# A change to a kernel

A Trainium2 kernel in raw Bass for eight cores. Each change is traced through the code before it is run; then its result is given, and at the end why.

## The inputs

The reference program's inputs, by name, type and shape, before any split over the cores:

~~~text
L0_attn_x: float32 [2, 2048, 256]
L0_attn_Wq: float32 [256, 256]
L0_attn_bq: float32 [256]
L0_attn_Wk: float32 [256, 256]
L0_attn_bk: float32 [256]
L0_attn_Wv: float32 [256, 256]
L0_attn_bv: float32 [256]
L0_attn_Wo: float32 [256, 256]
L0_attn_bo: float32 [256]
L0_attn_W_cross: float32 [16, 16, 16]
L0_attn_shift_weights: float32 [16, 8]
L0_attn_gate: float32 [16]
L0_ffn_w1_w: float32 [1024, 256]
L0_ffn_w1_s: float32 [1024]
L0_ffn_w2_w: float32 [1024, 256]
L0_ffn_w2_s: float32 [1024]
L0_ffn_h1_w: float32 [1024, 1024]
L0_ffn_h1_s: float32 [1024]
L0_ffn_h2_w: float32 [1024, 1024]
L0_ffn_h2_s: float32 [1024]
L0_ffn_w3_w: float32 [256, 1024]
L0_ffn_w3_s: float32 [256]
L0_c: float32 [2, 256]
L0_wmod: float32 [256, 1536]
L1_attn_w_in: float32 [256, 768]
L1_attn_b_in: float32 [768]
L1_attn_sf_w: float32 [768, 3]
L1_attn_sf_b: float32 [768]
L1_attn_f_w1: float32 [3, 64]
L1_attn_f_b1: float32 [64]
L1_attn_freq1: float32 [64]
L1_attn_f_w2: float32 [64, 64]
L1_attn_f_b2: float32 [64]
L1_attn_freq2: float32 [64]
L1_attn_f_w3: float32 [64, 64]
L1_attn_f_b3: float32 [64]
L1_attn_freq3: float32 [64]
L1_attn_f_wout: float32 [64, 256]
L1_attn_filt_bias: float32 [256]
L1_attn_w_out: float32 [256, 256]
L1_attn_b_out: float32 [256]
L1_ffn_wqkv: float32 [2, 256, 1536]
L1_ffn_q_scale: float32 [2, 64]
L1_ffn_k_scale: float32 [2, 64]
L1_ffn_wo: float32 [2, 512, 256]
L1_ffn_ln_g: float32 [2, 256]
L1_ffn_ln_b: float32 [2, 256]
L1_ffn_w1: float32 [2, 256, 1364]
L1_ffn_b1: float32 [2, 1364]
L1_ffn_w2: float32 [2, 682, 256]
L1_ffn_b2: float32 [2, 256]
L1_c: float32 [2, 256]
L1_wmod: float32 [256, 1536]
~~~

## The kernel

This version passes the check below. Parts that the changes do not touch are left out, as marked.

~~~python
import itertools
from contextlib import ExitStack
import numpy as np
import concourse.bass as bass
from concourse import mybir
from concourse.alu_op_type import AluOpType as ALU
F32 = mybir.dt.float32
F32R = mybir.dt.float32r
BF16 = mybir.dt.bfloat16
ACT = mybir.ActivationFunctionType
AX_X = mybir.AxisListType.X
CORES = 8
NB = 2
SPLIT = CORES // NB
P = 128
D = 256
DC = D // P
S = 2048
# ... lines 19 to 22 left out
BIG = 2.0 ** 100
# ... lines 24 to 61 left out
BELOW, ABOVE = 0, 1
HALF = P // 2
# ... lines 64 to 69 left out
ALL = Tiles(0, 512, 4)
# ... lines 71 to 77 left out
class Core:
    def __init__(self, nc, stack, io):
        self.nc, self.io, self.stack = nc, io, stack
        sb = lambda n, sh, d=F32: stack.enter_context(nc.sbuf_tensor(n, sh, d))
# ... lines 82 to 85 left out
        self.lower2 = sb("lower2", [P, 2, P], BF16)
        self.above2 = sb("above2", [P, 2, P], BF16)
        self.below2 = sb("below2", [P, 2, P], BF16)
        self.mask = sb("mask", [P, 2, P], BF16)
# ... lines 90 to 92 left out
        self.PS = stack.enter_context(nc.psum_tensor("PS", [P, 8, 512], F32))
# ... lines 94 to 102 left out
class Weights:
    def __init__(self, core, stack, tag, arrays):
        self.loaded = core.sem(tag + "loaded")
        self.buf, self.moves = {}, []
        for name, shape, sources in arrays:
            buf = stack.enter_context(core.nc.sbuf_tensor(tag + name, shape, F32))
            self.buf[name] = buf
            self.moves += [(buf[index], src) for index, src in sources]
# ... lines 111 to 120 left out
    for at in cols:
# ... lines 122 to 126 left out
def setup(core, H, weights, wm, wm_in):
    nc, io, mod, PS = core.nc, core.io, core.mod, core.PS
# ... lines 129 to 137 left out
    with ExitStack() as st:
        sb = lambda n, s, d=F32: st.enter_context(nc.sbuf_tensor(n, s, d))
# ... lines 140 to 151 left out
        with nc.Block() as block:
# ... lines 153 to 166 left out
            def _(pool):
# ... lines 168 to 172 left out
                nc.gpsimd.memset(core.lower2[:], 0.0)
                nc.gpsimd.memset(core.above2[:], 0.0)
                nc.gpsimd.memset(core.below2[:], 0.0)
                nc.gpsimd.memset(core.mask[:], 0.0).then_inc(filled, 1)
# ... lines 177 to 180 left out
                nc.gpsimd.affine_select(out=core.lower[:], in_=core.lower[:], compare_op=ALU.not_equal, fill=-BIG,
                                        base=0, pattern=eye, channel_multiplier=1)
                nc.gpsimd.affine_select(out=core.mask[:, BELOW], in_=core.mask[:, BELOW], compare_op=ALU.is_ge, fill=1.0,
                                        base=0, pattern=[[1, P]], channel_multiplier=-1)
                nc.gpsimd.affine_select(out=core.mask[:, ABOVE], in_=core.mask[:, ABOVE], compare_op=ALU.is_ge, fill=1.0,
                                        base=0, pattern=[[-1, P]], channel_multiplier=1).then_inc(picked, 1)
                for tile in range(2):
                    rows = slice(HALF * tile, HALF * (tile + 1))
                    pool.wait_ge(picked, 1 + tile)
                    for part in range(2):
                        nc.gpsimd.affine_select(out=core.lower2[rows, part], in_=core.lower2[rows, part], compare_op=ALU.not_equal,
                                                fill=-BIG, base=HALF * part, pattern=eye, channel_multiplier=1)
                        nc.gpsimd.affine_select(out=core.below2[rows, part], in_=core.below2[rows, part], compare_op=ALU.is_ge,
                                                fill=1.0, base=-HALF * part, pattern=[[1, P]], channel_multiplier=-1)
                        op = nc.gpsimd.affine_select(out=core.above2[rows, part], in_=core.above2[rows, part], compare_op=ALU.is_ge,
                                                     fill=1.0, base=HALF * part, pattern=[[-1, P]], channel_multiplier=1)
# ... lines 197 to 229 left out
            def _(pe):
                def network(layer):
                    wait(pe, sin_s, layer)
                    for k, at in enumerate(halves):
# ... lines 234 to 239 left out
                def tap_sums(c):
                    pe.wait_ge(sin_s, 3)
                    wait(pe, taps_s, 2 * c)
                    for k, at in enumerate(halves):
# ... lines 244 to 265 left out
            def _(dve):
# ... lines 267 to 273 left out
                def argument(layer):
                    dve.wait_ge(net_ps, layer + 1)
                    wait(dve, sin_s, layer)
                    then(nc.vector.tensor_scalar(arg[:], PS[:, NET, 0:HT], bf[:, 2 * layer:2 * layer + 1], bf[:, 2 * layer + 1:2 * layer + 2],
                                                 ALU.add, ALU.mult))
                    then(nc.vector.tensor_scalar(turns[:], arg[:], 1.0 / TWO_PI, ROUND, ALU.mult, ALU.add))
                    then(nc.vector.tensor_scalar(turns[:], turns[:], ROUND, None, ALU.subtract))
                    then(nc.vector.scalar_tensor_tensor(arg[:], turns[:], -PI2_HI, arg[:], ALU.mult, ALU.add))
                    then(nc.vector.scalar_tensor_tensor(arg[:], turns[:], -PI2_LO, arg[:], ALU.mult, ALU.add))
                    then(nc.vector.tensor_scalar(arg[:], arg[:], PI_IN, -PI_IN, ALU.min, ALU.max))
                def decayed(c):
                    for k in range(2):
                        dve.wait_ge(tap_ps, 2 * c + k + 1)
                        at = slice(FRONT + k * HT, FRONT + (k + 1) * HT)
                        nc.vector.tensor_tensor(taps[:, c, at], PS[:, TAPS + k, 0:HT], decay[:, c, k * HT:(k + 1) * HT],
                                                ALU.mult).then_inc(taps_s, 1)
                def norm_modulation():
# ... lines 291 to 293 left out
                    nc.vector.tensor_scalar(mod[:, 0, CA], mod[:, 0, CA], 1.0, None, ALU.add).then_inc(scaled, 1)
# ... lines 295 to 312 left out
class Norm:
    def __init__(self, core, st, tag, n, T, src, dst, scale, bias, ring=4):
        self.core, self.n, self.T, self.src, self.dst, self.scale, self.bias, self.ring = core, n, T, src, dst, scale, bias, ring
        self.mean, self.centred, self.squared, self.var, self.logged, self.rstd, self.normed, self.done = (
            core.sem(f"{tag}_{x}") for x in ("mean", "centred", "squared", "var", "logged", "rstd", "normed", "done"))
        sb = lambda name, sh: st.enter_context(core.nc.sbuf_tensor(f"{tag}_{name}", sh, F32))
# ... lines 319 to 343 left out
    def scale_shift(self, dve, u):
        nc, x = self.core.nc, self.xc[u % 4]
        dve.wait_ge(self.rstd, u + 1)
        for c in range(DC):
            op = nc.vector.tensor_tensor(x[:, c], x[:, c], self.rs[u % 2][:], ALU.mult)
        op.then_inc(self.normed, 1)
        dve.wait_ge(self.normed, u + 1)
        for c in range(DC):
            op = nc.vector.tensor_scalar(self.dst(c, u), x[:, c], self.scale(c), self.bias(c), ALU.mult, ALU.add)
# ... lines 353 to 364 left out
def layernorm(core, tag, n, T, src, dst, scale, bias, ahead, sync_work=None, pool_work=None, vector_work=None):
# ... lines 366 to 405 left out
def products(nc, out, pairs):
    for k, ((l_hi, l_lo), (r_hi, r_lo)) in enumerate(pairs):
# ... lines 408 to 415 left out
NBLK = S // P
QBLK0 = WIN0 // P
T0 = ALL.w
TB = T0 // P
# ... lines 420 to 424 left out
RING = 4
NPT = 3
PAIRS = NBLK // 2
assert AUG <= HALF
# ... lines 429 to 437 left out
class Stacks:
    def __init__(self, core, st):
        sb = lambda n, sh: st.enter_context(core.nc.sbuf_tensor("a0s_" + n, sh, F32R))
        self.core = core
# ... lines 442 to 446 left out
        sb = lambda n, sh: st.enter_context(self.core.nc.sbuf_tensor("a0s_" + n, sh, F32R))
        self.QS += [sb(f"QS{p}", [P, S]) for p in range(1, RING)]
        self.KS += [sb(f"KS{p}", [P, S // 2]) for p in range(1, RING)]
    def load(self, queue, h, half, done, first=0, end=S):
        at, rows = HALF * half, slice(h * HD0, (h + 1) * HD0)
# ... lines 452 to 458 left out
        for copy, part in enumerate((HI, LO, HI)):
            queue.dma_start(spread(ks[at + copy * HD0:at + (copy + 1) * HD0, blocks].bitcast(F32)),
                            by_parity(k[part, rows, first:end])).then_inc(done, 16)
        queue.dma_start(qs[at + 2 * HD0:at + 3 * HD0, first:end].bitcast(F32), q[LO, rows, first:end]).then_inc(done, 16)
    def constants(self, queue, p, half, pad_row, one_rows):
        at = HALF * half
# ... lines 465 to 470 left out
def attn0_project(core, H, VV, W, pad_row, one_rows, stacks):
    nc, io, PS = core.nc, core.io, core.PS
# ... lines 473 to 480 left out
    AT = {item: n for n, item in enumerate(ITEMS)}
# ... lines 482 to 484 left out
    with ExitStack() as st:
        sb = lambda n, sh, d=F32: st.enter_context(nc.sbuf_tensor("a0p_" + n, sh, d))
# ... lines 487 to 491 left out
        Hh, Hl = ([sb(f"H_{x}{b}", [P, DC, T0], F32R) for b in range(2)] for x in ("hi", "lo"))
        Wh, Wl = (sb(f"w_{x}", [P, 3, DC, D], F32R) for x in ("hi", "lo"))
        parts = [sb(f"parts{b}", [P, 2, N_PARTS, DC, T0], F32R) for b in range(2)]
        with nc.Block() as block:
            @block.sync
            def _(sp):
                sp.dma_start(pad[:], io["pad_keys"]).then_inc(pad_in, 16)
                for u in range(ALL.n):
                    for w, x in ((1, KI), (0, QI)):
                        sp.wait_ge(bank_read, AT[u, x] + 1)
                        for part in range(N_PARTS):
                            dst = core.qk_parts[w, part].rearrange("(c p) s -> p c s", p=P)[:, :, ALL.at(u)]
                            sp.dma_start(dst, parts[u % 2][:, w, part].bitcast(F32)).then_inc(parts_out[u % 2], 16)
# ... lines 505 to 510 left out
                    if u + 1 < ALL.n:
                        for half in range(2):
                            stacks.load(sp, 0, half, stacks.first_in[u], u * T0, (u + 1) * T0)
# ... lines 514 to 519 left out
            def _(act):
# ... lines 521 to 530 left out
                for n, (u, x) in enumerate(ITEMS):
# ... lines 532 to 552 left out
            def _(dve):
# ... lines 554 to 557 left out
                for n, (k, w) in enumerate(((KW_, wk), (VW, wv))):
# ... lines 559 to 563 left out
                for c in range(DC):
                    nc.vector.scalar_tensor_tensor(A[:, c], wc[:, c], g[:, c:c + 1], wm[:, c], ALU.mult, ALU.add).then_inc(mixed, 1)
                dve.wait_ge(mixed, 1 + DC)
                nc.vector.tensor_scalar(A[:], A[:], float(HD0) ** -0.5, None, ALU.mult).then_inc(mixed, 1)
                dve.wait_ge(filled, 1)
                for n, (u, x) in enumerate(ITEMS):
                    b = u % 2
                    if x == KI:
# ... lines 572 to 574 left out
                        for c in range(DC):
                            op = nc.vector.scalar_tensor_tensor(parts[b][:, 1, LO, c], bank((u, x), c), bk[:, c:c + 1],
                                                                parts[b][:, 1, HI, c].bitcast(F32), ALU.add, ALU.subtract)
# ... lines 578 to 590 left out
                    else:
                        dve.wait_ge(q_hi, u + 1)
                        for c in range(DC):
                            op = nc.vector.scalar_tensor_tensor(parts[b][:, 0, LO, c], bank((u, x), c), bmix[:, c:c + 1],
                                                                parts[b][:, 0, HI, c].bitcast(F32), ALU.add, ALU.subtract)
                        op.then_inc(bank_read, 1)
            @block.tensor
            def _(pe):
                for n, (u, x) in enumerate(ITEMS):
# ... lines 600 to 625 left out
def attn0_scores(core, VV, pad_row, one_rows, stacks):
    nc, io, PS = core.nc, core.io, core.PS
    names = "neg_clear vu mx_set p1_read neg coarse part m_sb exp_done pv_done o_sb"
    neg_clear, vu, mx_set, p1_read, neg_s, coarse_s, part_s, m_sb, exp_done, pv_done, o_sb = (
        core.sem("a0s_" + n) for n in names.split())
    p1_ps, s_ps = ([core.sem(f"a0s_{n}{half}") for half in range(2)] for n in ("p1_ps", "s_ps"))
    stack_in, rows_in = stacks.stack_in, stacks.rows_in
    m_in = [core.sem(f"a0s_m_in{b}") for b in range(2)]
    o_out = [core.sem(f"a0s_o_out{b}") for b in range(2)]
    N_IN, N_ROWS, N_MAX, N_OUT = 16 * 10, 16 * 6, 16 * 2, 16 * 4
    OB, SB, P1B = 0, 1, 5
    P1_RING = 3
    SUMS_AT = 0, 1
    def width(q, j, half):
        return P * max(0, min(4 * j + 3, (q - half) // 2) - 4 * j + 1)
    def halves(q, j):
        return sorted((half for half in range(2) if width(q, j, half)), key=lambda half: is_diag(q, j, half))
    def is_diag(q, j, half):
        return q % 2 == half and q // 8 == j
    def first_query(m, qc):
        return max(2 * m * P, qc * T0, QBLK0 * P)
    def is_diag2(m, qc):
        return m >= QBLK0 // 2 and first_query(m, qc) == 2 * m * P
    def s_width(m, qc, half):
        return (qc + 1) * T0 - first_query(m, qc) - P * half * is_diag2(m, qc)
    def first_block(g, kt):
        return next(i for i in range(NBLK // 4 + 1) if 4 * i + g >= max(kt, QBLK0))
    S2 = [(h, m, qc) for h in range(NH0) for m in range(PAIRS) for qc in range(4) if (qc + 1) * T0 > 2 * m * P]
    S2_AT = {key: x for x, key in enumerate(S2)}
    def order():
        VECTOR = lambda columns: columns / 0.96 + 150
        SCALAR = lambda columns: columns / 1.2 + 170
        SCORES = lambda columns, diag: columns / 2.2 + 20 + 110 * diag
        VALUES = lambda kt: max(460, sum(T0 - P * first_block(g, kt) for g in range(4)) / 2.33 + 250)
        ISSUE, SEEN, TO_VECTOR, CUT, TURN, TURNED, LEAVE, RELOAD = 30, 100, 200, 1750, 250, 3900, 590, 4000
        VECTOR_SOON, SCALAR_SOON = 1200, 900
        first = [(h, q, j, half) for h in range(NH0) for q in range(QBLK0, NBLK) for j in range(q // 8 + 1) for half in halves(q, j)]
        second = [(*s, half) for s in S2 for half in range(2)]
        third = [(h, kt) for h in range(NH0) for kt in range(NBLK)]
        at, tile, dve, act = 0.0, [0.0, 0.0], 0.0, 0.0
        read, written, freed, summed, left, placed, turns = [], [], [], {}, {}, {}, []
        n1 = n2 = n3 = 0
        out = []
        while n1 < len(first) or n2 < len(second) or n3 < len(third) or turns:
            while len(freed) < len(written) // 2:
                h, m, qc = S2[len(freed)]
                behind = PAIRS * h + m - NPT
                if behind >= 0 and behind not in summed or h and (m, qc) == SUMS_AT and PAIRS * h - 1 not in summed:
                    break
                act = max(act, written[2 * len(freed) + 1] + TO_VECTOR, summed.get(behind, 0))
                act += SCALAR(sum(s_width(m, qc, half) for half in range(2))) + 170 * is_diag2(m, qc)
                freed.append(act)
                if h and (m, qc) == SUMS_AT:
                    left[h - 1] = act = max(act, summed[PAIRS * h - 1] + TO_VECTOR) + LEAVE
            slot = read[len(read) - P1_RING] + SEEN if len(read) >= P1_RING else 0.0
            ready = []
            if turns:
                ready.append((max(at, slot, turns[0][1], *tile), 0, "t"))
            if n1 < len(first):
                h, q, j, half = first[n1]
                begin = max(at, slot, tile[half])
                if h < RING:
                    ready.append((begin, 1 if dve - begin < VECTOR_SOON else 5, "p"))
                elif PAIRS * (h - RING + 1) - 1 in summed:
                    begin = max(begin, summed[PAIRS * (h - RING + 1) - 1] + RELOAD)
                    ready.append((begin, 1 if dve - begin < VECTOR_SOON else 5, "p"))
            if n2 < len(second) and second[n2][0] in placed and n2 // 2 - 2 < len(freed):
                h, m, qc, half = second[n2]
                begin = max(at, placed[h], tile[half], freed[n2 // 2 - 2] + SEEN if n2 >= 4 else 0)
                ready.append((begin, 2 if act - begin < SCALAR_SOON else 4, "s"))
            if n3 < len(third):
                h, kt = third[n3]
                last = S2_AT[h, kt // 2, 3]
                if last < len(freed) and (h == 0 or kt or h - 1 in left):
                    ready.append((max(at, freed[last] + SEEN, left[h - 1] + SEEN if h and not kt else 0, *tile), 3, "o"))
            begin, _, what = min(ready)
            if what == "t":
                h = turns.pop(0)[0]
                tile, at = [begin + TURN] * 2, begin + ISSUE
                dve = max(dve, begin + TURN + TO_VECTOR) + VECTOR(P)
                read.append(dve)
                placed[h] = dve + TURNED
# ... lines 708 to 714 stand in the diff
                n1 += 1
                if n1 == len(first) or first[n1][0] != h:
                    dve += 250
                    turns.append((h, dve + CUT))
            elif what == "s":
                h, m, qc, half = second[n2]
                tile[half], at = begin + SCORES(s_width(m, qc, half), is_diag2(m, qc)), begin + ISSUE
                written.append(tile[half])
                out.append((what, second[n2]))
                n2 += 1
            else:
                h, kt = third[n3]
                tile = [begin + VALUES(kt)] * 2
                at = tile[0] - 50
                if kt % 2:
                    summed[PAIRS * h + kt // 2] = tile[0]
                out.append((what, third[n3]))
                n3 += 1
        return out
    ORDER = order()
    P1 = [key for what, key in ORDER if what in "pt"]
# ... lines 736 to 741 stand in the diff
        stacks.more(st)
        QS, KS = stacks.QS, stacks.KS
        VU = [sb(f"VU{p}", [P, NBLK, HD0 + 1]) for p in range(RING)]
        PT = [sb(f"PT{k}", [P, 2, S]) for k in range(NPT)]
        mx = [sb(f"mx{b}", [P, NBLK, 4]) for b in range(2)]
        neg = [sb(f"neg{b}", [P, NBLK]) for b in range(2)]
        coarse = [sb(f"coarse{b}", [P, NBLK], BF16) for b in range(2)]
# ... lines 749 to 754 stand in the diff
            def _(sp):
                def maxima(h):
                    sp.wait_ge(m_sb, h + 1)
                    for half in range(2):
                        dst = QS[h % RING][HALF * half + STK:HALF * half + AUG, :].bitcast(F32)
                        sp.dma_start(spread(dst), mrow[h % 2][:].bitcast(F32)).then_inc(m_in[h % 2], 16)
                stacks.load(sp, 0, 0, stacks.first_in[ALL.n - 1], S - T0)
                for h in range(1, RING):
                    for half in range(2):
                        stacks.load(sp, h, half, stack_in[h % RING])
                        stacks.constants(sp, h, half, pad_row, one_rows)
                maxima(0)
                for h in range(NH0):
                    if h + 1 < NH0:
                        maxima(h + 1)
                    if h + RING < NH0:
                        sp.wait_ge(pv_done, PAIRS * (h + 1))
                        for half in range(2):
                            stacks.load(sp, h + RING, half, stack_in[h % RING])
                    sp.wait_ge(o_sb, h + 1)
                    for g in range(4):
                        i0 = first_block(g, 0)
                        dst = core.o_dram[h].rearrange("f (i g c) -> g f i c", g=4, c=P)[g]
                        src = O[h % 2][32 * g:32 * g + HD0 + 1, :].rearrange("f (i c) -> f i c", c=P)
                        sp.dma_start(dst[:, i0:], src[:, i0:]).then_inc(o_out[h % 2], 16)
                for b in range(2):
                    sp.wait_ge(o_out[b], N_OUT * NH0 // 2)
            @block.gpsimd
            def _(pool):
                def unpack(h):
                    wait(pool, pv_done, PAIRS * (h - RING + 1))
                    nc.gpsimd.tensor_copy(VU[h % RING][:], VV[:, :, h, :]).then_inc(vu, 1)
                def split(h):
                    b = h % 2
                    pool.wait_ge(neg_s, h + 1)
                    if h >= 2:
                        pool.wait_ge(p1_ps[0], P1_DONE[h - 2,])
                    nc.gpsimd.tensor_copy(coarse[b][:], neg[b][:]).then_inc(coarse_s, 1)
                    pool.wait_ge(coarse_s, h + 1)
                    nc.gpsimd.tensor_copy(mparts[b][:, HI], coarse[b][:]).then_inc(part_s, 1)
                    nc.gpsimd.tensor_tensor(mparts[b][:, LO], neg[b][:], coarse[b][:], ALU.subtract).then_inc(part_s, 1)
                for h in range(RING):
                    unpack(h)
                for h in range(NH0):
                    split(h)
                    if RING <= h + 2 < NH0:
                        unpack(h + 2)
            @block.vector
            def _(dve):
# ... lines 804 to 810 stand in the diff
                    dve.wait_ge(p1_ps[tile_of(key)], P1_DONE[key])
                    if len(key) == 1:
                        wait(dve, m_in[h % 2], N_MAX * (h // 2))
                        nc.vector.tensor_copy(mrow[h % 2][:], ps[0:N_PARTS * NBLK, 0:P]).then_inc(m_sb, 1)
                        dve.wait_ge(m_sb, h + 1)
# ... lines 816 to 823 stand in the diff
                        nc.vector.tensor_reduce(neg[h % 2][:], mx[h % 2][:], AX_X, ALU.max, negate=True).then_inc(neg_s, 1)
                        dve.wait_ge(neg_s, h + 1)
            @block.scalar
            def _(act):
                stacks.load(act, 0, 1, stacks.first_in[ALL.n - 1], S - T0)
                nc.scalar.preload_act_table_set("exp_and_others")
                def sums(h):
                    act.wait_ge(pv_done, PAIRS * (h + 1))
                    wait(act, o_out[h % 2], N_OUT * (h // 2))
                    nc.scalar.copy(O[h % 2][:], PS[:, OB]).then_inc(o_sb, 1)
                for x, (h, m, qc) in enumerate(S2):
                    for half in range(2):
                        act.wait_ge(s_ps[half], x + 1)
                    wait(act, pv_done, PAIRS * h + m - NPT + 1)
                    lo, at, pt = first_query(m, qc), SB + 2 * (x % 2), PT[(PAIRS * h + m) % NPT]
                    if is_diag2(m, qc):
                        nc.scalar.activation(pt[:, 0, lo:(qc + 1) * T0], PS[:, at, lo - qc * T0:T0], ACT.Exp)
                        lo += P
                        nc.scalar.activation(pt[:, 1, lo:(qc + 1) * T0], PS[:, at + 1, lo - qc * T0:T0], ACT.Exp).then_inc(exp_done, 1)
                    else:
                        nc.scalar.activation(pt[:, :, lo:(qc + 1) * T0], PS[:, at:at + 2, lo - qc * T0:T0], ACT.Exp).then_inc(exp_done, 1)
                    if h and (m, qc) == SUMS_AT:
                        sums(h - 1)
                sums(NH0 - 1)
            @block.tensor
            def _(pe):
                tile = lambda half, k: slice(HALF * half, HALF * half + k)
                def pass1(h, q, j, half):
                    key = h, q, j, half
                    slot = P1_AT[key]
                    if key == P1_FIRST[h]:
                        pe.wait_ge(rows_in[h % RING], N_ROWS)
                    if h == 0:
                        if q % TB == 0 or key == P1_FIRST[h]:
                            pe.wait_ge(stacks.first_in[q // TB], N_IN)
# ... lines 859 to 872 stand in the diff
                    pe.wait_ge(part_s, 2 * (h + 1))
                    nc.tensor.transpose(PS[:, P1B + slot % P1_RING, 0:P], mparts[h % 2][:].rearrange("p a q -> p (a q)"),
                                        core.ident[:]).then_inc(p1_ps[0], 1)
                def pass2(h, m, qc, half):
                    x = S2_AT[h, m, qc]
                    if m == 0 and qc == 0 and half == 0:
                        pe.wait_ge(m_in[h % 2], N_MAX * (h // 2 + 1))
                    wait(pe, exp_done, x - 1)
                    diag = is_diag2(m, qc)
                    lo = (qc + 1) * T0 - s_width(m, qc, half)
                    ps = PS[:, SB + 2 * (x % 2) + half, lo - qc * T0:T0]
                    if diag:
                        for part in range(2):
                            nc.tensor.matmul(ps[:, 0:P], core.lower2[tile(half, HALF), part], core.below2[tile(half, HALF), part],
                                             start=(part == 0), stop=True, skip_group_check=True)
                    nc.tensor.matmul(ps, KS[h % RING][tile(half, AUG), m * P:(m + 1) * P],
                                     QS[h % RING][tile(half, AUG), lo:(qc + 1) * T0],
                                     start=not diag, stop=True, skip_group_check=diag).then_inc(s_ps[half], 1)
                def values(h, kt):
                    m, half = divmod(kt, 2)
                    y = PAIRS * h + m
                    if kt == 0:
                        pe.wait_ge(vu, h + 1)
                        wait(pe, o_sb, h)
                    pe.wait_ge(exp_done, S2_AT[h, m, 3] + 1)
                    probs = PT[y % NPT][:, half].rearrange("p (i g c) -> p g i c", g=4, c=P)
                    for g in range(4):
                        i0, ends = first_block(g, kt), 4 * first_block(g, 0) + g
                        if i0 == NBLK // 4:
                            continue
                        mm = nc.tensor.matmul(PS[32 * g:32 * g + HD0 + 1, OB, i0 * P:T0], VU[h % RING][:, kt],
                                              probs[:, g, i0:], start=(kt == 0), stop=(kt >= ends),
                                              skip_group_check=(kt > ends))
                    if half == 1:
                        mm.then_inc(pv_done, 1)
                for what, key in ORDER:
                    {"p": pass1, "t": turn, "s": pass2, "o": values}[what](*key)
def attn0_out(core, wm, wm_in):
    nc, io, PS, X = core.nc, core.io, core.PS, core.X
    T = WINDOW.w
    w_in, sums_in, recip, recip_out, gbo_s, o_ready, o_ps, o_sb, x_done = (
        core.sem("a0o_" + n) for n in "w_in sums_in recip recip_out gbo normed o_ps o_sb x_done".split())
    tile_in = [core.sem(f"a0o_tile_in{b}") for b in range(2)]
    mod_ps, mod_sb, gate_parts, mod_done = (core.sem("a0o_" + n) for n in "mod_ps mod_sb gate_parts mod_done".split())
    mod, MOD = core.mod, 4
    rows = P // NH0
    pieces = lambda ap: ap[:, WIN0:S].rearrange("h (a t) -> h a t", a=rows)
    with ExitStack() as st:
        sb = lambda n, sh, d=F32: st.enter_context(nc.sbuf_tensor("a0o_" + n, sh, d))
        wo, bv, bo, gbo = sb("wo", [P, DC, D]), sb("bv", [P, DC]), sb("bo", [P, DC]), sb("gbo", [P, DC])
        sums = sb("sums", [P, (S - WIN0) // rows])
        sgn, mag = sb("sgn", [P, 2, 2, DC]), sb("mag", [P, 2, 2, DC])
        oh = [sb(f"oh{b}", [P, DC, T]) for b in range(2)]
        o = [sb(f"o{b}", [P, DC, T]) for b in range(2)]
        r = [sb(f"r{b}", [P, DC, T]) for b in range(2)]
        y = [sb(f"y{b}", [P, DC, T]) for b in range(2)]
        with nc.Block() as block:
            @block.sync
            def _(sp):
                sp.dma_start(sums[:], pieces(core.o_dram[:, HD0])).then_inc(sums_in, 16)
                sp.dma_start(wo[:], io["woT"].rearrange("(k p) o -> p k o", p=P)).then_inc(w_in, 16)
                sp.dma_start(bv[:], io["bv"]).then_inc(w_in, 16)
                sp.dma_start(bo[:], io["bo"]).then_inc(w_in, 16)
                sp.wait_ge(recip, 1)
                sp.dma_start(pieces(core.recip_dram), sums[:]).then_inc(recip_out, 16)
                sp.wait_ge(recip_out, 16)
                for u in range(WINDOW.n):
                    b, at = u % 2, WINDOW.at(u)
                    wait(sp, o_ready, 2 * (u - 2) + 1)
                    for c in range(DC):
                        heads = slice(c * HPC, (c + 1) * HPC)
                        src = core.o_dram[heads, 0:HD0, at]
                        sp.dma_start(oh[b][:, c], src).then_inc(tile_in[b], 16)
                        src = core.recip_dram[heads, at].unsqueeze(1).broadcast_to([HPC, HD0, T])
                        sp.dma_start(r[b][:, c], src).then_inc(tile_in[b], 16)
            @block.vector
            def _(dve):
                dve.wait_ge(sums_in, 16)
                nc.vector.reciprocal(sums[:], sums[:]).then_inc(recip, 1)
                def modulation():
# ... lines 953 to 955 left out
                    for j, w in enumerate((GA, GB)):
                        nc.vector.tensor_scalar(sgn[:, j], mod[:, :, w], 0.0, 2.0, ALU.is_ge, ALU.mult).then_inc(gate_parts, 1)
                        nc.vector.scalar_tensor_tensor(mag[:, j], mod[:, :, w], -1.0, mod[:, :, w],
                                                       ALU.mult, ALU.max).then_inc(gate_parts, 1)
# ... lines 960 to 962 left out
                    for j, w in enumerate((GA, GB)):
                        nc.vector.scalar_tensor_tensor(mod[:, :, w], sgn[:, j], -1.0, mag[:, j],
                                                       ALU.add, ALU.mult).then_inc(mod_done, 1)
                    nc.vector.tensor_scalar(mod[:, 1, CA], mod[:, 1, CA], 1.0, None, ALU.add).then_inc(mod_done, 1)
                    nc.vector.tensor_scalar(mod[:, :, CB], mod[:, :, CB], 1.0, None, ALU.add).then_inc(mod_done, 1)
                    dve.wait_ge(mod_done, 4)
                    nc.vector.tensor_tensor(gbo[:], core.mod[:, 0, GA], bo[:], ALU.mult).then_inc(gbo_s, 1)
                def prepare(u):
# ... lines 971 to 975 left out
                    nc.vector.tensor_tensor(o[b][:], oh[b][:], r[b][:], ALU.mult).then_inc(o_ready, 1)
                    dve.wait_ge(o_ready, 2 * u + 1)
                    for c in range(DC):
                        op = nc.vector.tensor_scalar(o[b][:, c], o[b][:, c], bv[:, c:c + 1], None, ALU.add)
                    op.then_inc(o_ready, 1)
                def add(u):
                    dve.wait_ge(o_sb, u + 1)
                    nc.vector.tensor_tensor(X[:, :, WINDOW.at(u)], X[:, :, WINDOW.at(u)], y[u % 2][:], ALU.add).then_inc(x_done, 1)
                for u in range(WINDOW.n + 1):
# ... lines 985 to 988 left out
                    if u >= 1:
                        add(u - 1)
# ... lines 991 to 1017 left out
        self.half, self.layer, self.o, self.n_k, self.n_out, self.source = half, layer, o, n_k, n_out, source
PAIR_, H1, H2, W3 = range(4)
HALVES = 2
RAW, CUT = 2, 3
# ... lines 1022 to 1024 left out
        sb = lambda n, sh, d=F32: st.enter_context(core.nc.sbuf_tensor("f0_" + n, sh, d))
# ... lines 1026 to 1031 left out
        for half in range(HALVES):
# ... lines 1033 to 1041 left out
def ffn0(core, H, W):
    nc, io, PS, X = core.nc, core.io, core.PS, core.X
# ... lines 1044 to 1051 left out
    for half in range(HALVES):
# ... lines 1053 to 1056 left out
    before = {PAIR_: ("H", DC), H1: (PAIR_, FC), H2: (H1, FC), W3: (H2, FC)}
    items = lambda *layers: [(c, t) for c in chunks if c.layer in layers for t in range(TPH)]
    pair_at = {(c.half, c.o, t): i for i, (c, t) in enumerate(items(PAIR_))}
    dense_at = {(c.half, c.layer, c.o, t): i for i, (c, t) in enumerate(items(H1, H2))}
    w3_at = {(c.half, c.o, t): i for i, (c, t) in enumerate(items(W3))}
# ... lines 1062 to 1068 left out
    with ExitStack() as st:
        sb = lambda n, sh, d=F32: st.enter_context(nc.sbuf_tensor("f0_" + n, sh, d))
# ... lines 1071 to 1081 left out
        with nc.Block() as block:
# ... lines 1083 to 1090 left out
            def _(pe):
# ... lines 1092 to 1102 left out
                for m, c in enumerate(chunks):
# ... lines 1104 to 1139 left out
            def _(dve):
                dve.wait_ge(scales_in, 16 * 5)
                nc.vector.tensor_tensor(g3[:], core.mod[:, 0, GB], s3[:], ALU.mult).then_inc(done_s, 1)
                nc.vector.scalar_tensor_tensor(s12[:], s1[:], 0.5, s2[:], ALU.mult, ALU.mult).then_inc(done_s, 1)
                nc.vector.tensor_scalar(s1h[:], s1[:], 0.5, None, ALU.mult).then_inc(scales, 1)
# ... lines 1145 to 1159 left out
                for m, c in enumerate(chunks):
# ... lines 1161 to 1167 left out
                    for t in range(TPH):
                        if c.layer == PAIR_:
# ... lines 1170 to 1173 left out
                            nc.vector.scalar_tensor_tensor(hf[i % 2][:], th[i % 2][:], 1.0, g1, ALU.add, ALU.mult).then_inc(half_s, 1)
                            dve.wait_ge(half_s, i + 1)
                            dve.wait_ge(pair_ps, 2 * (i + 1))
                            nc.vector.scalar_tensor_tensor(tmp[p % TMP][:], hf[i % 2][:], s12[:, c.o:c.o + 1], g2, ALU.mult, ALU.mult).then_inc(gate_s, 1)
                            dve.wait_ge(gate_s, i + 1)
                            cut_piece(c.half, PAIR_, c.o, t, tmp[p % TMP][:])
                        elif c.layer == W3:
                            dve.wait_ge(w3_ps, w3_at[c.half, c.o, t] + 1)
                            x = X[:, c.o, WINDOW.at(c.half * TPH + t)]
                            nc.vector.scalar_tensor_tensor(x, PS[:, TPH * c.o + t, 0:T], g3[:, c.o:c.o + 1], x, ALU.mult, ALU.add).then_inc(x_done, 1)
# ... lines 1184 to 1190 left out
    at = WINDOW.at(u)
    return slice(at.start - KEEP0, at.stop - KEEP0)
def kept(u):
    at = WINDOW.at(u)
# ... lines 1195 to 1199 left out
        self.core = core
# ... lines 1201 to 1212 left out
def conv_inputs(core, H, VB, X0, R, W, strips):
    nc, io, PS = core.nc, core.io, core.PS
# ... lines 1215 to 1219 left out
    before = [sum(len(c) for c in chunks[:u]) for u in range(WINDOW.n)]
    edges = {}
    for k, end in enumerate(ENDS):
# ... lines 1223 to 1227 left out
    for u in range(WINDOW.n):
        ready = [j for j in range(NJ) if newest(j) < WINDOW.at(u).stop and (u == 0 or newest(j) >= WINDOW.at(u).start)]
        ready.sort(key=newest)
# ... lines 1231 to 1233 left out
    with ExitStack() as st:
        sb = lambda n, sh, d=F32: st.enter_context(nc.sbuf_tensor("ci_" + n, sh, d))
# ... lines 1236 to 1239 left out
        with nc.Block() as block:
# ... lines 1241 to 1245 left out
            def _(pe):
# ... lines 1247 to 1253 left out
                def turn(u):
                    pe.wait_ge(v_s, DC * (u + 1))
                    for n, (tile, windows) in enumerate(turns):
# ... lines 1257 to 1261 left out
                        for i, j in enumerate(windows):
# ... lines 1263 to 1274 left out
            def _(act):
                act.wait_ge(W.loaded, W.all)
                def take(u):
                    wait(act, hist, u - 1)
                    for m, o in enumerate(chunks[u], before[u]):
                        act.wait_ge(pj_ps, m + 1)
                        nc.scalar.activation(U[u % 2][:, o, 2:2 + T], PS[:, o, 0:T], ACT.Identity, bias=bi[:, o:o + 1]).then_inc(pj_sb, 1)
                def spread(u):
                    for n, (tile, windows) in enumerate(turns):
# ... lines 1284 to 1286 left out
                        for i, j in enumerate(windows):
# ... lines 1288 to 1295 left out
            def _(dve):
# ... lines 1297 to 1303 left out
                for m, (u, o) in enumerate(items):
# ... lines 1305 to 1308 left out
                    if u in edges:
                        k, off = edges[u]
                        x = U[b][:, o, off:off + 2]
                        nc.vector.tensor_scalar(x, x, edge[:, k:k + 1], None, ALU.mult).then_inc(edge_s, 1)
# ... lines 1313 to 1317 left out
                    nc.vector.tensor_scalar(a, U[b][:, o, 2:2 + T], fw[:, o, 2:3], fb[:, o:o + 1], ALU.mult, ALU.add).then_inc(tap_s, 1)
                    dve.wait_ge(tap_s, n_tap + 1)
                    nc.vector.scalar_tensor_tensor(a, U[b][:, o, 1:1 + T], fw[:, o, 1:2], a, ALU.mult, ALU.add).then_inc(tap_s, 1)
# ... lines 1321 to 1323 left out
                    nc.vector.scalar_tensor_tensor(dst, U[b][:, o, 0:T], fw[:, o, 0:1], a, ALU.mult, ALU.add).then_inc(uc_s, 1)
                    if o >= 2 * DC:
                        dve.wait_ge(uc_s, m + 1)
                        nc.vector.tensor_tensor(tokens_back(VB, c, WINDOW.at(u)), a, X1[:, c], ALU.mult).then_inc(v_s, 1)
# ... lines 1328 to 1332 left out
                for n, (_, windows) in enumerate(turns):
                    if by_dve(n):
                        dve.wait_ge(tr_ps, n + 1)
                        for i, j in enumerate(windows):
                            op = nc.vector.tensor_scalar(R[:, :, j], PS[:, 6 + n % 2, i * D:(i + 1) * D], valid[:, j:j + 1], None, ALU.mult)
                        op.then_inc(rr2_s, 1)
def long_conv(core, R, strips):
    nc, PS = core.nc, core.PS
# ... lines 1341 to 1343 left out
    SPS = STRIP // QUADS
    SLOTS = D // QUADS
    PARTS = 4
    PER_PART = strips.n // PARTS
    with ExitStack() as st:
        Rs = [st.enter_context(nc.sbuf_tensor(f"lc_R{k}", [P, STRIP, NJ], F32)) for k in range(STRIPS)]
        Y = st.enter_context(nc.sbuf_tensor("lc_Y", [P, SLOTS, OW], F32))
        with nc.Block() as block:
# ... lines 1352 to 1382 left out
            def _(act):
# ... lines 1384 to 1386 left out
                for g in range(strips.n):
# ... lines 1388 to 1393 left out
                    if (g + 1) % PER_PART == 0:
                        part, slots = g // PER_PART, slice((g + 1 - PER_PART) * SPS, (g + 1) * SPS)
                        act.drain().then_inc(y_sb, 1)
                        act.wait_ge(y_sb, part + 1)
# ... lines 1398 to 1400 left out
def conv_out(core, VB, X0):
    nc, io, PS, X = core.nc, core.io, core.PS, core.X
# ... lines 1403 to 1405 left out
    with ExitStack() as st:
        sb = lambda n, sh, d=F32: st.enter_context(nc.sbuf_tensor("co_" + n, sh, d))
# ... lines 1408 to 1412 left out
        with nc.Block() as block:
# ... lines 1414 to 1422 left out
            def _(dve):
                dve.wait_ge(w_in, 48)
                nc.vector.tensor_tensor(gbo[:], core.mod[:, 1, GA], bo[:], ALU.mult).then_inc(gbo_s, 1)
                for u in range(CONV.n):
                    dve.wait_ge(y_in[u], 16)
                    for c in range(DC):
                        op = nc.vector.scalar_tensor_tensor(z[u][:, c], tokens_back(VB, c, CONV.at(u)), fb[:, c:c + 1], yc[u][:, c],
                                                            ALU.mult, ALU.add)
                    op.then_inc(z_s, 1)
                    dve.wait_ge(z_s, 2 * u + 1)
                    nc.vector.tensor_tensor(z[u][:], z[u][:], X0[:, :, at_kept(u)], ALU.mult).then_inc(z_s, 1)
                for u in range(CONV.n):
                    dve.wait_ge(o_sb, u + 1)
                    nc.vector.tensor_tensor(X[:, :, CONV.at(u)], X[:, :, CONV.at(u)], y[u][:], ALU.add).then_inc(x_done, 1)
# ... lines 1437 to 1460 left out
NW = LT // P
# ... lines 1462 to 1490 left out
def steps_of(layer):
    steps, units, windows, qwindows = [], 0, 0, 0
    for n, (keys, queries) in enumerate(zip(KEY_TILES[layer], QUERY_TILES[layer])):
# ... lines 1494 to 1507 left out
def attn1(core, layer, Y, Yn, W, tab, masks, zero_edge):
    nc, io, PS = core.nc, core.io, core.PS
# ... lines 1510 to 1513 left out
    v_ps, v_sb, s_ps, mx_s, nb_s, exp_s, rsum_s, norm_s, tr_ps, pt_s, pv_ps, o_sb, wo_ps, y_done, edge_s = (
        core.sem(tag + n) for n in
        "v_ps v_sb s_ps mx nb exp rsum norm tr_ps pt pv_ps o_sb wo_ps y_done edge".split())
    SC, TR, OB, PJ, SW, SS = (0, 1), (2, 3), 4, 5, 6, 7
    steps_list = steps_of(layer)
    TM = max(x.w for x in steps_list)
    with ExitStack() as st:
        sb = lambda n, sh, d=F32: st.enter_context(nc.sbuf_tensor(tag + n, sh, d))
# ... lines 1522 to 1528 left out
        rq, mx, nb, sums, rsum = (sb(n, [P, NW, NH1]) for n in ("rq", "mx", "nb", "sums", "rsum"))
# ... lines 1530 to 1535 left out
        def slots(att, prj, attend, project, after=None):
# ... lines 1537 to 1555 left out
        with nc.Block() as block:
            @block.tensor
            def _(pe):
                pe.wait_ge(W.loaded, W.all)
                def step(att, prj):
                    def attend(s):
# ... lines 1562 to 1564 left out
                        if s < att.n_units:
# ... lines 1566 to 1569 left out
                            for j in range(2):
# ... lines 1571 to 1573 left out
                                mm = nc.tensor.matmul(out, QT[rows, c, w * P:(w + 1) * P],
                                                      KT[rows, c, (w - 1) * P + ks.start:(w - 1) * P + ks.stop],
                                                      start=False, stop=True, skip_group_check=True)
# ... lines 1577 to 1717 left out
            def _(dve):
                dve.wait_ge(W.loaded, W.all)
                def step(att, prj):
                    def attend(s):
                        if s == 0:
                            dve.wait_ge(rq_s, att.u + 1)
                        if s < att.n_units:
                            n = att.units + s
                            dve.wait_ge(s_ps, n + 1)
                            nc.vector.tensor_reduce(heads(mx, att, s), scores(s, keys(att, s)), AX_X, ALU.max).then_inc(mx_s, 1)
                            dve.wait_ge(mx_s, n + 1)
                            nc.vector.scalar_tensor_tensor(heads(nb, att, s), heads(mx, att, s), -1.0, heads(rq, att, s), ALU.mult, ALU.mult
                                                           ).then_inc(nb_s, 1)
                        if 1 <= s <= att.n_units:
# ... lines 1732 to 1735 left out
                            for j in range(2):
                                op = nc.vector.tensor_scalar(p[:, j, ks], p[:, j, ks], heads(rsum, att, s - 1)[:, j:j + 1], None, ALU.mult)
                            op.then_inc(norm_s, 1)
                    def project(x):
# ... lines 1740 to 1746 left out
                        if IC <= y < QK:
# ... lines 1748 to 1750 left out
                            nc.vector.tensor_tensor(KT[:, y - IC, at(prj)], kn[:, 0:prj.w], rn[y % 2][:, 0:prj.w], ALU.mult).then_inc(roped, 1)
                        y = x - 1
                        if 0 <= y < QK:
# ... lines 1754 to 1760 left out
                            nc.vector.scalar_tensor_tensor(t1[:, 0:prj.w], raw[y % 2][:, 0:prj.w], sc[:, a, 0:1], tab[:, 2 * a, at(prj)], ALU.mult, ALU.mult
                                                           ).then_inc(t1_s, 1)
                            dve.wait_ge(swap_ps, n + 1)
                            nc.vector.scalar_tensor_tensor(t2[:, 0:prj.w], PS[:, SW, 0:prj.w], sc[:, a, 1:2], tab[:, 2 * a + 1, at(prj)], ALU.mult,
                                                           ALU.mult).then_inc(t2_s, 1)
# ... lines 1766 to 1770 left out
                            if a == 0:
                                nc.vector.tensor_tensor(QT[:, c, at(prj)], t1[:, 0:prj.w], t2[:, 0:prj.w], ALU.add).then_inc(roped, 1)
                            else:
                                if c >= 1:
                                    dve.wait_ge(roped, n)
                                nc.vector.tensor_tensor(kn[:, 0:prj.w], t1[:, 0:prj.w], t2[:, 0:prj.w], ALU.add).then_inc(ksum, 1)
                    slots(att, prj, attend, project)
                    if att:
# ... lines 1779 to 1781 left out
                        for c in range(DC):
                            op = nc.vector.tensor_tensor(Yn[:, c, col(tokens)], Y[:, c, col(tokens)], PS[:, TR[c], 0:n], ALU.add)
# ... lines 1784 to 1793 left out
def ffn1(core, layer, Y, H, W, zero_edge):
    nc, io, PS, X = core.nc, core.io, core.PS, core.X
# ... lines 1796 to 1802 left out
    with ExitStack() as st:
        sb = lambda n, sh, d=F32: st.enter_context(nc.sbuf_tensor(tag + n, sh, d))
# ... lines 1805 to 1812 left out
        both = lambda parts, *index: tuple(p[index] for p in parts)
# ... lines 1814 to 1818 left out
        with nc.Block() as block:
# ... lines 1820 to 1877 left out
            def _(dve):
# ... lines 1879 to 1891 left out
                for u in range(tiles.n):
                    for x in range(HC):
# ... lines 1894 to 1896 left out
                        nc.vector.scalar_tensor_tensor(hid[x % 2][0:HCS[x]], PS[0:HCS[x], 2 * (x % 2), 0:T], b1[0:HCS[x], 0, x:x + 1],
                                                       gl[x % 2][0:HCS[x]], ALU.add, ALU.mult).then_inc(hid_s, 1)
# ... lines 1899 to 1908 left out
                    for c in range(DC):
                        y = Y[:, c, col(tiles.at(u))]
                        op = nc.vector.scalar_tensor_tensor(y, PS[:, 4 + 2 * u + c, 0:T], b2[:, c:c + 1], y, ALU.add, ALU.add)
                    op.then_inc(y_done, 1)
                    if last:
                        dve.wait_ge(y_done, u + 1)
                        for c in range(DC):
                            op = nc.vector.scalar_tensor_tensor(xt[u][:, c], Y[:, c, col(tiles.at(u))], core.mod[:, 1, GB, c:c + 1],
                                                                X[:, c, tiles.at(u)], ALU.mult, ALU.add)
# ... lines 1918 to 1922 left out
def local_layers(core):
    nc, io, mod = core.nc, core.io, core.mod
    zeroed, tab_in, pad_in, masked, edge_s = (core.sem("ll_" + n) for n in "zeroed tab_in pad_in masked edge".split())
    with ExitStack() as st:
        sb = lambda n, sh, d=F32: st.enter_context(nc.sbuf_tensor(n, sh, d))
# ... lines 1928 to 1935 left out
        def zero_edge(buf):
            x = buf[:, :, EDGE:EDGE + 1]
            return nc.vector.tensor_scalar(x, x, edge[:, EDGE_K:EDGE_K + 1], None, ALU.mult)
# ... lines 1939 to 1945 left out
        def clear(pool):
            nc.gpsimd.memset(Y[:, :, 0:1], 0.0)
            nc.gpsimd.memset(Z[:], 0.0).then_inc(zeroed, 1)
            nc.gpsimd.tensor_scalar(not_self[:], core.ident[:], -1.0, 1.0, ALU.mult, ALU.add).then_inc(zeroed, 1)
            pool.wait_ge(zeroed, 2)
        def prepare(dve):
# ... lines 1952 to 1956 left out
            for k in (BELOW, ABOVE):
                nc.vector.tensor_tensor(masks[:, 1:, k * P:(k + 1) * P], windows(core.mask[:, k]),
                                        pads[:, k * P:(NW - 1 + k) * P].rearrange("p (w t) -> p w t", t=P), ALU.max).then_inc(masked, 1)
            dve.wait_ge(masked, 2)
            own = masks[:, 1:, P:2 * P]
            nc.vector.tensor_tensor(own, own, windows(not_self[:]), ALU.mult).then_inc(masked, 1)
            dve.wait_ge(masked, 3)
# ... lines 1964 to 1966 left out
        for layer, (src, dst) in enumerate(((Y, Z), (Z, Y))):
# ... lines 1968 to 1980 left out
        core = Core(nc, stack, io)
# ... lines 1982 to 2036 left out
    half = np.arange(0, HD1, 2, dtype=f32)
# ... lines 2038 to 2047 left out
def stretch_constants(k):
# ... lines 2049 to 2051 left out
    return {"pad_keys": np.where(pad, np.float32(-BIG), np.float32(0))[None],
# ... lines 2053 to 2130 left out
~~~

## The check

Each version is built for the chip and then run in the instruction-level simulator with its race detector on. The run must end, and the outputs must be finite and agree with the reference within bounds. A version can fail by a data race, a semaphore race, a deadlock, NaN or inf, wrong values, a read of memory that it has not written, or a refusal by the build. The simulator fills memory that was never written with NaN and refuses most reads of bytes that still belong to an earlier tile.

## Change 1, to the kernel above

~~~diff
--- before.py
+++ after.py
@@ -708,7 +708,7 @@
                 out.append((what, (h,)))
             elif what == "p":
                 h, q, j, half = first[n1]
-                tile[half], at = begin + SCORES(width(q, j, half), is_diag(q, j, half)), begin + ISSUE
+                tile[half], at = begin + SCORES(width(q, j, half), 0), begin + ISSUE
                 dve = max(dve, tile[half] + TO_VECTOR) + VECTOR(width(q, j, half))
                 read.append(dve)
                 out.append((what, first[n1]))
@@ -736,6 +736,7 @@
     P1_AT = {key: slot for slot, key in enumerate(P1)}
     tile_of = lambda key: 0 if len(key) == 1 else key[3]
     P1_DONE = {key: sum(tile_of(k) == tile_of(key) for k in P1[:slot + 1]) for slot, key in enumerate(P1)}
+    LATE = [slot for slot, key in enumerate(P1) if len(key) > 1 and is_diag(*key[1:])]
     P1_FIRST = {h: next(key for key in P1 if key[0] == h and len(key) > 1) for h in range(NH0)}
     with ExitStack() as st:
         sb = lambda n, sh, d=F32: st.enter_context(nc.sbuf_tensor("a0s_" + n, sh, d))
@@ -749,6 +750,8 @@
         mparts = [sb(f"mparts{b}", [P, P // NBLK, NBLK]) for b in range(2)]
         mrow = [sb(f"mrow{b}", [N_PARTS * NBLK, P], F32R) for b in range(2)]
         O = [sb(f"O{b}", [P, T0]) for b in range(2)]
+        late = sb("late", [P, T0])
+        masked = [sb(f"masked{b}", [P, T0]) for b in range(2)]
         with nc.Block() as block:
             spread = lambda ap: ap.rearrange("r (e c) -> r e c", c=P)
             @block.sync
@@ -804,7 +807,10 @@
                 for b in range(2):
                     nc.vector.memset(mx[b][:], -3e38).then_inc(mx_set, 1)
                     nc.vector.memset(mparts[b][:], 0.0).then_inc(neg_clear, 1)
-                dve.wait_ge(mx_set, 2)
+                nc.vector.memset(late[:], 0.0).then_inc(mx_set, 1)
+                dve.wait_ge(mx_set, 3)
+                nc.vector.tensor_scalar(late[:, T0 - P:], core.mask[:, ABOVE], -BIG, None, ALU.mult).then_inc(mx_set, 1)
+                dve.wait_ge(mx_set, 4)
                 dve.wait_ge(neg_clear, 2)
                 for slot, key in enumerate(P1):
                     h, ps = key[0], PS[:, P1B + slot % P1_RING]
@@ -816,8 +822,15 @@
                         dve.sem_inc(p1_read, 1)
                         continue
                     h, q, j, half = key
-                    nc.vector.tensor_reduce(mx[h % 2][:, q, 2 * j + half:2 * j + half + 1], ps[:, 0:width(q, j, half)],
-                                            AX_X, ALU.max).then_inc(p1_read, 1)
+                    most, w = mx[h % 2][:, q, 2 * j + half:2 * j + half + 1], width(q, j, half)
+                    if is_diag(q, j, half):
+                        d = LATE.index(slot)
+                        if d >= 2:
+                            dve.wait_ge(p1_read, LATE[d - 2] + 1)
+                        nc.vector.tensor_tensor_reduce(masked[d % 2][:, 0:w], ps[:, 0:w], late[:, T0 - w:], 1.0, -3e38, ALU.add, ALU.max,
+                                                       most).then_inc(p1_read, 1)
+                    else:
+                        nc.vector.tensor_reduce(most, ps[:, 0:w], AX_X, ALU.max).then_inc(p1_read, 1)
                     if q == NBLK - 1 and j == 1 and half == halves(q, j)[-1]:
                         dve.wait_ge(p1_read, slot + 1)
                         wait(dve, part_s, 2 * (h - 1))
@@ -859,14 +872,10 @@
                     elif key == P1_FIRST[h]:
                         pe.wait_ge(stack_in[h % RING], N_IN * (h // RING + (h % RING > 0)))
                     wait(pe, p1_read, slot - P1_RING + 1)
-                    ps, w, diag = PS[:, P1B + slot % P1_RING], width(q, j, half), is_diag(q, j, half)
-                    if diag:
-                        for part in range(2):
-                            nc.tensor.matmul(ps[:, w - P:w], core.lower2[tile(half, HALF), part], core.above2[tile(half, HALF), part],
-                                             start=(part == 0), stop=True, skip_group_check=True)
+                    ps, w = PS[:, P1B + slot % P1_RING], width(q, j, half)
                     nc.tensor.matmul(ps[:, 0:w], QS[h % RING][tile(half, STK), q * P:(q + 1) * P],
                                      KS[h % RING][tile(half, STK), j * T0:j * T0 + w],
-                                     start=not diag, stop=True, skip_group_check=diag).then_inc(p1_ps[half], 1)
+                                     start=True, stop=True).then_inc(p1_ps[half], 1)
                 def turn(h):
                     slot = P1_AT[h,]
                     wait(pe, p1_read, slot - P1_RING + 1)
~~~

### Trace

1. The hunks in diff order.
   - `order()`: `SCORES(width(q, j, half), 0)` drops the diagonal surcharge, which can alter `ORDER` and hence `P1`.
   - `LATE`: a new list of the slots of `P1` that are diagonal.
   - Buffers: `late` [P, T0] and two `masked` [P, T0], all F32 in SBUF.
   - Vector prologue: a memset of `late`, `mx_set` waits of 3 and 4, and a write of `late[:, T0 - P:]` from `core.mask[:, ABOVE]`.
   - Vector loop: diagonal slots use `tensor_tensor_reduce` into `masked[d % 2]` and `most`; the others keep `tensor_reduce`.
   - Tensor queue: the two mask matmuls go; the scores matmul always has `start=True, stop=True`.

2. Order of issue. Could a different `ORDER` deadlock? `P1`, `P1_AT`, `P1_DONE`, `P1_FIRST` and `LATE` all derive from the same list, so both queues number slots alike. The heap's conditions stay: `n2 // 2 - 2 < len(freed)` for the scores, `last < len(freed)` for the values, `summed` for reloads and `placed` for pass 2. They order by event and not by the altered number. Among the dependencies outside the model is this one: Pool runs `unpack(h + 2)` between `split(h)` and `split(h + 1)`. After `split(2)`, `unpack(4)` waits for `pv_done >= PAIRS`, head 0's values, and the turn of head 3 needs `split(3)`. The turn of head 3 must therefore follow head 0's last values in `ORDER`. Pass 1 is paced by `slot = read[len(read) - P1_RING] + SEEN`, three slots ahead of Vector at most, and Vector's modelled cost per slot (`columns / 0.96 + 150`) is unchanged. Head 0's pass 2 becomes eligible 5 to 6 us after its last pass-1 slot (`CUT`, `TURN`, `TURNED`), while three more heads of pass 1 come before turn 3. A saving of 110 ns on a few Tensor instructions is far smaller than that gap. The exact emitted list cannot be printed by hand, so a small doubt stays.

3. The mask's values. `core.mask[:, ABOVE]` starts at 0.0 and its select keeps the input where p - column >= 0 and fills 1.0 elsewhere, so it is 1 where column > p. The tensor_scalar gives -2^100 there and -0.0 elsewhere. The removed product used `lower2` with -BIG where column = row + 64 * part, against `above2`, filled by p + 64 * part - column < 0. Summed over two parts that is -BIG where column > query row. The two masks are the same.

4. Alignment with the keys. Is the diagonal block always the last P columns? Take q = 10, half 0, j = 1: width = 128 * (min(7, 5) - 4 + 1) = 256, and the blocks are keys 8 and 10. `late[:, 256:512]` has zeros for its first 128 columns and the mask for the last 128, hence key block 10. For q = 15, half 1, j = 1: 128 * (7 - 4 + 1) = 512, and `late[:, 0:512]` masks its last 128, block 15. For q = 8, half 0, j = 1: width 128, and `late[:, 384:512]` is all mask. For q = 9, half 0 there is no diagonal and the plain reduce runs over complete earlier blocks. The removed code masked `ps[:, w - P:w]`, the same columns.

5. Prologue on Vector. Who writes `late` before its first read? The memset covers all 512 columns and makes the third `mx_set` increment. The skill's VectorE page warns that back-to-back Vector instructions do not make read-after-write safe without a semaphore; here `dve.wait_ge(mx_set, 3)` separates the overlapping writes and `wait_ge(mx_set, 4)` separates the last write from the loop. All four increments come from Vector. At threshold 3 exactly three have been issued, since the fourth stands behind the wait, so no other increment can meet it. The `mx` memsets are covered by the same waits.

6. `core.mask` itself. Pool wrote it in `setup`, in an earlier block; both selects there cover all partitions. `local_layers` still reads `core.mask[:, k]` later, so it is a live persistent tensor. The new read does not modify it. No printed line writes it after `setup`.

7. Ring of `masked`. Two successive diagonal slots use different buffers. For d = 2 the code waits `p1_read >= LATE[0] + 1`. Each slot adds one to `p1_read`: the reduces by completion, the turn by `dve.sem_inc(p1_read, 1)`, issued only after `dve.wait_ge(m_sb, h + 1)`. The turn's increment therefore cannot overtake: its copy has completed, and Vector is strict FIFO. A value of LATE[d-2] + 1 means slot LATE[d-2] has completed. Since that slot is earlier on the same queue, the wait cannot hang. For the last d the same inequality holds, as `LATE` ascends. Nothing reads `masked`.

8. The new operation. Its operands are one PSUM tensor, one SBUF tensor, an SBUF output and a [P, 1] accumulator. The PSUM page allows at most one PSUM tensor input on VectorE; `ps` is the only one. All start at partition 0 and all are F32 and aligned. The sum is (score + late) * 1.0, then a max seeded with -3e38, which is finite and below -2^101, so a padded masked key does not change the result. The skill does not give this builder's positional order. The printed sequence scale, seed, two operations, accumulator agrees with the types passed.

9. `most` and later readers. After the head's last slot `dve.wait_ge(p1_read, slot + 1)` precedes the `neg` reduce, so the accumulator has landed if the increment belongs to the instruction's completion. Head h + 2 rewrites `mx[h % 2]` behind `dve.wait_ge(neg_s, h + 1)`. No order is missing.

10. Tensor side. With the mask matmuls gone, does any wait go too? The waits on `rows_in`, `first_in`, `stack_in` and `p1_read` remain above. `start=True` over `ps[:, 0:w]` overwrites the columns that are read. Banks 5, 6 and 7 rotate; slot n writes after `p1_read >= n - 2`, when slot n - 3 has been read. Two row tiles reusing a bank are separated by that wait. `lower2` and `below2` still serve pass 2; `above2` becomes unused, which harms nothing.

11. Space. The growth is 3 * 2048 = 6144 bytes per partition. PT holds 48 KiB, QS 32 KiB and KS 16 KiB, but the sizes of persistent buffers are left out, so the total cannot be formed. No printed line shows an overflow.

12. Weighing. No fault was found on the printed lines. The riskiest new access is the reuse of `masked[d % 2]`, closed by `dve.wait_ge(p1_read, LATE[d - 2] + 1)`, with `late`'s first read closed by `dve.wait_ge(mx_set, 4)`. What remains is a build refusal over space or the new instruction, and a deadlock from the re-timed order; each is unlikely. The forecast is that the check is passed.

Verdict before the run: it passes the check (chance of passing: 82 in 100).

### Result

The version passed the check. It also gave the right result on a Trainium2 chip.

## Why change 1 passed

A near version failed with a data race:

~~~text
RaceCondition: Single-core race (core 0)
WRITE(a0s_masked1) without proper synchronization with prior op WRITE(a0s_masked1) which is DVE instruction #92, but this WRITE is only synchronized with DVE instructions through #91.
[cut]
~~~

From that version to this one:

~~~diff
--- before.py
+++ after.py
@@ -737,4 +737,5 @@
     tile_of = lambda key: 0 if len(key) == 1 else key[3]
     P1_DONE = {key: sum(tile_of(k) == tile_of(key) for k in P1[:slot + 1]) for slot, key in enumerate(P1)}
+    LATE = [slot for slot, key in enumerate(P1) if len(key) > 1 and is_diag(*key[1:])]
     P1_FIRST = {h: next(key for key in P1 if key[0] == h and len(key) > 1) for h in range(NH0)}
     with ExitStack() as st:
@@ -824,5 +825,8 @@
                     most, w = mx[h % 2][:, q, 2 * j + half:2 * j + half + 1], width(q, j, half)
                     if is_diag(q, j, half):
-                        nc.vector.tensor_tensor_reduce(masked[slot % 2][:, 0:w], ps[:, 0:w], late[:, T0 - w:], 1.0, -3e38, ALU.add, ALU.max,
+                        d = LATE.index(slot)
+                        if d >= 2:
+                            dve.wait_ge(p1_read, LATE[d - 2] + 1)
+                        nc.vector.tensor_tensor_reduce(masked[d % 2][:, 0:w], ps[:, 0:w], late[:, T0 - w:], 1.0, -3e38, ALU.add, ALU.max,
                                                        most).then_inc(p1_read, 1)
                     else:
~~~

The easiest place to break was the scratch output of the new `tensor_tensor_reduce`. Nothing reads `masked`, but two diagonal slots that take the same buffer both write it, and the checker wants those writes ordered by a wait even on the one Vector queue.

The passing version counts diagonals: `d = LATE.index(slot)`, buffer `masked[d % 2]`, and before the write `dve.wait_ge(p1_read, LATE[d - 2] + 1)`. Slot `LATE[d - 2]` is the last writer of that buffer. Every slot adds one to `p1_read`, in order on Vector, so that value is reached only when that write has completed.

The near version chose `masked[slot % 2]` and had no such wait. The wait that stands before every slot, on `p1_ps`, orders Vector against the Tensor queue, and through the `p1_read` wait there (`slot - P1_RING + 1`) it covers only the slots up to the third before; the loop's other waits stand only at a turn or at a head's last slot. Two diagonal slots of equal parity may be nearer than that. The message shows it: a write of `a0s_masked1` follows DVE instruction #92, also a write of it, while Vector was synchronised only through #91. One instruction was missing. The message does not give the two slots. The rule that decides the case comes from the message: a second Vector write of the same bytes needs a wait or an explicit drain that covers the first.

The trace in hindsight. The forecast was right. Step 7 decided it: it took the ring of `masked`, found the wait on `LATE[d - 2] + 1` and showed that it covers the buffer's last writer and cannot hang.

One step is false in part. Step 2 says "A saving of 110 ns on a few Tensor instructions"; every head and every query block from `QBLK0` has one diagonal, so the saving falls on one pass-1 product per query block per head. Its "5 to 6 us" is short as well: besides `CUT`, `TURN` and `TURNED` (5900 ns) the model adds 250, `TO_VECTOR` (200) and `VECTOR(P)` (about 283), so the gap is at least about 6.6 us. Its conclusion, no deadlock, stands by the run.

Step 2 did not print the order. Steps 6 and 11 lean on left-out lines, and step 8 on an argument order read from the call. The result settles these doubts: the order does not deadlock, the space suffices, and the build takes the instruction.

To carry over. When a Vector instruction gains a scratch output that nothing reads, check that each reuse of its buffer stands behind a wait or an explicit drain covering the last write, also where the ring is indexed by a slot number of which those writes are a subset.
